# A change to a kernel

A Trainium2 kernel in raw Bass. Each change is traced through the code before it is run; then its result is given, and at the end why.

## The inputs

From the reference program:

~~~python
kernel_name = 'mk_perceiver_d1_seqx_r4_b5f116'
~~~

The reference program's inputs, by name, type and shape:

~~~text
x: float32 [2, 256, 256]
ctx_1024: float32 [2, 4096, 256]
mask_1x1xSxS2_bk0: bool [1, 1, 256, 4096]
L0_xattn_wq: float32 [256, 256]
L0_xattn_wk: float32 [256, 256]
L0_xattn_wv: float32 [256, 256]
L0_xattn_wo: float32 [256, 256]
L0_attn_Wq: float32 [256, 256]
L0_attn_bq: float32 [256]
L0_attn_Wk: float32 [256, 256]
L0_attn_bk: float32 [256]
L0_attn_Wv: float32 [256, 256]
L0_attn_bv: float32 [256]
L0_ffn_gate_w: float32 [256, 8]
L0_ffn_gate_up_w: float32 [8, 256, 1024]
L0_ffn_down_w: float32 [8, 512, 256]
~~~

## The kernel

This version passes the check below. Parts that the changes do not touch are left out, as marked.

~~~python
from contextlib import ExitStack
import concourse.bass as bass
from concourse import mybir
F32 = mybir.dt.float32
F32R = mybir.dt.float32r
BF16 = mybir.dt.bfloat16
I32 = mybir.dt.int32
U8 = mybir.dt.uint8
ALU = mybir.AluOpType
ACT = mybir.ActivationFunctionType
AX = mybir.AxisListType.X
P = 128
B, Q, E, S = 2, 256, 256, 4096
H, D = 16, 16
NH = B * H
T = B * Q // P
KIN = E // P
CK = 512
NC = S // CK
KT = S // P
UNITS = 8
UK = S // UNITS
UT = UK // P
STEPS = NH * UNITS
GROUP = 16
NE, F = 8, 512
FT = F // P
PARTS = 3
STACK = 6 * D
ROWS = STACK + PARTS
LEAD_A = 14
# ... lines 32 to 37 stand in the diff
LOADS = 6
def perceiver_block(nc, x, ctx_in, mask_q, mask_k, wq, wk, wv, wo, sq, bq, sk, bk, sv, bv, gate_w, up_w, down_w, out):
    k_parts = nc.dram_tensor("k_parts", (PARTS, NH, D, S), BF16, kind="Internal").ap()
    q_parts = nc.dram_tensor("q_parts", (PARTS, NH, D, Q), BF16, kind="Internal").ap()
    with ExitStack() as ctx:
        def sb(name, shape, dt=F32):
            return ctx.enter_context(nc.sbuf_tensor(name, shape, dt))
        def sem(name):
            return ctx.enter_context(nc.semaphore(name))
        V = sb("V", [P, NH, KT, D])
        qst = sb("qst", [P, SLOTS, Q], BF16)
        xs = sb("xs", [P, T, E])
        xn = sb("xn", [P, T, E])
# ... lines 51 to 56 stand in the diff
        ident = sb("ident", [P, P])
        ident_bf = sb("ident_bf", [P, P], BF16)
        fold = sb("fold", [P, 32])
        stats = sb("stats", [P, T, 6])
        mean_var = sb("mean_var", [P, T, 2])
        var_eps = sb("var_eps", [P, T])
        rstd = sb("rstd", [P, T])
        neg_half = sb("neg_half", [P, T])
        bias_qk = sb("bias_qk", [P, 2, KIN])
        bias_v = sb("bias_v", [1, E])
        ones_row = sb("ones_row", [1, P])
        group_bias = sb("group_bias", [P, P // GROUP, GROUP])
# ... lines 69 to 73 left out
        with ExitStack() as phase:
            def of_phase(name, shape, dt=F32):
                return phase.enter_context(nc.sbuf_tensor(name, shape, dt))
            ctx_raw = of_phase("ctx_raw", [P, 2, KIN, CK])
            ctx_high = of_phase("ctx_high", [P, 2, KIN, CK], F32R)
            ctx_low = of_phase("ctx_low", [P, 2, KIN, CK], F32R)
            kp = of_phase("kp", [P, 2, PARTS, CK], BF16)
            rest = of_phase("rest", [P, 2, CK])
            w_high = of_phase("w_high", [P, 2, KIN, E], F32R)
            w_low = of_phase("w_low", [P, 2, KIN, E], F32R)
        with ExitStack() as phase:
# ... lines 85 to 88 left out
            Vh = of_phase("Vh", [P, 2, KT, 32])
            unused = of_phase("unused", [P, 2, UK], BF16)
            kst_early = of_phase("kst_early", [P, 2, S], BF16)
            mask_bias = of_phase("mask_bias", [P, Q // P, S], BF16)
            mask_turned = of_phase("mask_turned", [P, len(PE_UNITS), UT, Q], BF16)
            mask_int = of_phase("mask_int", [P, len(POOL_UNITS), UT, Q], I32)
# ... lines 95 to 100 left out
        with ExitStack() as phase:
            def of_phase(name, shape, dt=F32):
                return phase.enter_context(nc.sbuf_tensor(name, shape, dt))
            xnT_high = of_phase("xnT_high", [P, KIN, B * Q], F32R)
            xnT_low = of_phase("xnT_low", [P, KIN, B * Q], F32R)
            up_high = of_phase("up_high", [P, 2, KIN, 2 * F], F32R)
            up_low = of_phase("up_low", [P, 2, KIN, 2 * F], F32R)
            down_high = of_phase("down_high", [P, 2, FT, E], F32R)
            down_low = of_phase("down_low", [P, 2, FT, E], F32R)
            hid_high = of_phase("hid_high", [P, 2, FT, B * Q], F32R)
            hid_low = of_phase("hid_low", [P, 2, FT, B * Q], F32R)
# ... lines 112 to 120 stand in the diff
        at = half
        q2T = V_flat[:, at:at + 1024].rearrange("p (a t) -> p a t", a=KIN)
        k2T = V_flat[:, at + 1024:at + 2048].rearrange("p (a t) -> p a t", a=KIN)
        v2 = V_flat[:, at + 2048:at + 3072].rearrange("p (t e) -> p t e", t=T)
        attn = V_flat[:, at + 3072:at + 4096].rearrange("p (t e) -> p t e", t=T)
        aT = V_flat[:, at + 4096:at + 5120].rearrange("p (t e) -> p t e", t=T)
        s2 = V_flat[:, at + 5120:at + 5632].rearrange("p (t k) -> p t k", t=T)
        p2 = V_flat[:, at + 5632:at + 6144].rearrange("p (t k) -> p t k", t=T)
        p2T = V_flat[:, at + 6144:at + 6656].rearrange("p (t k) -> p t k", t=T)
        silu = V_flat[:, at + 6656:at + 7680].rearrange("p (s t) -> p s t", s=2)
        hid = V_flat[:, at:at + 1024].rearrange("p (s t) -> p s t", s=2)
        ps_a = ctx.enter_context(nc.psum_tensor("ps_a", [P, 2, 512], F32))
        ps_b = ctx.enter_context(nc.psum_tensor("ps_b", [P, 2, 1024], F32))
        ps_v = ctx.enter_context(nc.psum_tensor("ps_v", [P, 512], F32))
        ps_m = ctx.enter_context(nc.psum_tensor("ps_m", [P, 512], F32))
        BANK = [ps_a[:, 0, :], ps_a[:, 1, :], ps_b[:, 0, 0:512], ps_b[:, 0, 512:1024],
                ps_b[:, 1, 0:512], ps_b[:, 1, 512:1024], ps_v[:, :], ps_m[:, :]]
        max_rows = ps_m[STACK:STACK + PARTS, 0:Q]
        o_cols = ps_m[:, Q:Q + 64].rearrange("p (t d) -> p t d", t=2)
        x_in, wq_in, wk_in, wv_in, wo_in, small_in = (sem(n) for n in ("x_in", "wq_in", "wk_in", "wv_in", "wo_in", "small_in"))
        mask_q_in, mask_k_in, self_in, out_done = (sem(n) for n in ("mask_q_in", "mask_k_in", "self_in", "out_done"))
        ctx_in_s = [sem(f"ctx_in{j}") for j in range(2)]
        k_out = [[sem(f"k_out{b}{e}") for e in range(2)] for b in range(B)]
        q_out = sem("q_out")
# ... lines 145 to 151 stand in the diff
        w_high_ready, w_split, ctx_high_ready, ctx_split = (sem(n) for n in ("w_high_ready", "w_split", "ctx_high_ready", "ctx_split"))
        k_rest = [sem(f"k_rest{j}") for j in range(2)]
        kl_ready = [sem(f"kl_ready{e}") for e in range(2)]
        v_stored = [sem(f"v_stored{j}") for j in range(2)]
        q_ps, q_high, q_split = sem("q_ps"), sem("q_high"), sem("q_split")
        a_ps, tiles_seen, a_max, chain, neg_ready, rows_ps, rows_ready = (sem(n) for n in ("a_ps", "tiles_seen", "a_max", "chain", "neg_ready", "rows_ps", "rows_ready"))
        b_ps, exp_done, pool_masked, pv_done, vh_ready = (sem(n) for n in ("b_ps", "exp_done", "pool_masked", "pv_done", "vh_ready"))
        oT_ready, o_ps, o_stored = sem("oT_ready"), sem("o_ps"), sem("o_stored")
        attn_ready, aT_ps, aT_ready, wo_ps = (sem(n) for n in ("attn_ready", "aT_ps", "aT_ready", "wo_ps"))
        qk2_ps, qk2_ready, v2_ps, v2_ready = (sem(n) for n in ("qk2_ps", "qk2_ready", "v2_ps", "v2_ready"))
        s2_ps, s2_ready, p2_ready, p2T_ps, p2T_ready, o2_ps = (sem(n) for n in ("s2_ps", "s2_ready", "p2_ready", "p2T_ps", "p2T_ready", "o2_ps"))
        gate_ps, gate_sub, gate_exp = sem("gate_ps"), sem("gate_sub"), sem("gate_exp")
        xnT_high_ready, xnT_split = sem("xnT_high_ready"), sem("xnT_split")
        up_high_ready, up_split, down_high_ready, down_split = (sem(n) for n in ("up_high_ready", "up_split", "down_high_ready", "down_split"))
# ... lines 166 to 171 stand in the diff
            for b in range(B):
                for e in range(2):
                    sp.sem_inc(k_out[b][e], 1)
            sp.dma_start(w_raw[:, 0], wk).then_inc(wk_in, 16)
            sp.dma_start(ctx_raw[:, 0], ctx_in[0]).then_inc(ctx_in_s[0], 16)
            sp.dma_start(w_raw[:, 1], wv).then_inc(wv_in, 16)
            sp.dma_start(ctx_raw[:, 1], ctx_in[1]).then_inc(ctx_in_s[1], 16)
            sp.dma_start(xs[:], x.rearrange("(t p) e -> p t e", p=P)).then_inc(x_in, 16)
            sp.dma_start(raw_k, mask_k.rearrange("(t p) q -> p t q", p=P)).then_inc(mask_k_in, 16)
            sp.dma_start(raw_q, mask_q.rearrange("(t p) k -> p t k", p=P)).then_inc(mask_q_in, 16)
            sp.dma_start(w_q[:], wq).then_inc(wq_in, 16)
            sp.dma_start(w_o[:], wo).then_inc(wo_in, 16)
            sp.dma_start(bias_qk[:, 0, :], bq).then_inc(small_in, 16)
# ... lines 185 to 198 stand in the diff
                sp.dma_start(kst[slot][80:96, :], k_parts[0, n]).then_inc(stack_in[slot], 16)
# ... lines 200 to 225 stand in the diff
            for n in range(2, SLOTS):
                load_stacks(n, n)
            with sp.Fori(0, NH // SLOTS - 1) as i:
                for slot in range(SLOTS):
                    n = sp.snap(i * SLOTS + (SLOTS + slot))
                    sp.wait_ge(b_ps, i * (SLOTS * UNITS) + (slot + 1) * UNITS)
                    load_stacks(n, slot)
# ... lines 233 to 236 left out
            sp.wait_ge(vh_ready, H)
# ... lines 238 to 253 left out
        def _(pool):
            for e in range(2):
                pool.sem_inc(kl_ready[e], 1)
            pool.memset(neg_half[:], -0.5).then_inc(pool_consts, 1)
            pool.memset(ident[:], 0.0).then_inc(pool_consts, 1)
            pool.memset(fold[:], 0.0).then_inc(pool_consts, 1)
            pool.memset(group_bias[:], 0.0).then_inc(pool_consts, 1)
            pool.wait_ge(pool_consts, 4)
            pool.affine_select(out=ident[:], in_=ident[:], compare_op=ALU.not_equal, fill=1.0, base=0,
                               pattern=[[-1, P]], channel_multiplier=1).then_inc(consts, 1)
# ... lines 264 to 274 stand in the diff
                                   pattern=[[-1, 32]], channel_multiplier=1).then_inc(pool_consts, 1)
                pool.wait_ge(pool_consts, 5 + g)
            pool.affine_select(out=group_bias[:], in_=group_bias[:], compare_op=ALU.is_ge, fill=-BIG, base=0,
                               pattern=[[-GROUP, P // GROUP], [0, GROUP]], channel_multiplier=1).then_inc(pool_consts, 1)
            pool.wait_ge(pool_consts, 9)
            pool.affine_select(out=group_bias[:], in_=group_bias[:], compare_op=ALU.is_ge, fill=-BIG, base=GROUP - 1,
                               pattern=[[GROUP, P // GROUP], [0, GROUP]], channel_multiplier=-1).then_inc(consts, 1)
# ... lines 282 to 300 stand in the diff
                        pool.wait_ge(exp_done, n * UNITS + (u + 1))
                        tile = probs[:, u % 4, :]
                        keep = mask_int[:, POOL_UNITS.index(u)].rearrange("p k q -> p (k q)")
                        pool.tensor_tensor(tile.bitcast(I32), tile.bitcast(I32), keep, ALU.mult).then_inc(pool_masked, 1)
            rstds(1)
            def low_weights(base, e):
                s = e % 2
                pool.wait_ge(up_high_ready, base + (e + 1))
                pool.tensor_tensor(up_low[:, s], up_sb[:, s], up_high[:, s].bitcast(F32), ALU.subtract).then_inc(up_split, 1)
                pool.wait_ge(down_high_ready, base + (e + 1))
                pool.tensor_tensor(down_low[:, s], down_sb[:, s], down_high[:, s].bitcast(F32),
                                   ALU.subtract).then_inc(down_split, 1)
            low_weights(0, 0)
            rstds(2)
            low_weights(0, 1)
            with pool.Fori(0, NE // 2 - 1) as i:
                for j in range(2):
                    low_weights(i * 2, j + 2)
        @block.scalar
# ... lines 320 to 365 stand in the diff
                act.wait_ge(b_ps, base + g + 1)
                if g >= 4:
                    act.wait_ge(pv_done, base + (g - 3))
                act.activation(probs[:, g % 4, :], ps_b[:, g % 2, :], ACT.Exp).then_inc(exp_done, 1)
            def copy_rows(base, n):
                act.wait_ge(rows_ps, base + n + 1)
                act.activation(qst[STACK:ROWS, n % SLOTS, :], max_rows, ACT.Copy).then_inc(rows_ready, 1)
            def copy_oT(base, n):
                act.wait_ge(pv_done, base * UNITS + UNITS * (n + 1))
                if n >= 2:
                    act.wait_ge(o_ps, base + (n - 1))
# ... lines 377 to 387 stand in the diff
                if s % UNITS == 4 and s // UNITS + 1 < NH:
                    copy_rows(heads, s // UNITS + 1)
                if s + LEAD_B < STEPS:
                    exp_unit(base, s + LEAD_B)
                if s % UNITS == 6 and s // UNITS + 1 < NH:
                    n = s // UNITS + 1
                    if n >= 2:
                        act.wait_ge(pv_done, base + UNITS * (n - 1))
                    copy_vh(heads + n, n % 2)
# ... lines 397 to 405 left out
            def high_up(base, e):
# ... lines 407 to 410 left out
                act.activation(up_high[:, s], up_sb[:, s], ACT.Copy).then_inc(up_high_ready, 1)
            def high_down(base, e):
# ... lines 413 to 416 left out
                act.activation(down_high[:, s], down_sb[:, s], ACT.Copy).then_inc(down_high_ready, 1)
            for t in range(T):
                act.wait_ge(aT_ps, t + 1)
                act.activation(aT[:, t, :], BANK[t][:, 0:E], ACT.Copy).then_inc(aT_ready, 1)
# ... lines 421 to 444 left out
            def gates(base, e):
                for f in range(FT):
                    act.wait_ge(up_ps, base * FT + (FT * e + f + 1))
                    act.activation(silu[:, f % 2, :], BANK[2 * (f % 2)], ACT.Silu).then_inc(silu_ready, 1)
                    act.wait_ge(hid_ready, base * FT + (FT * e + f + 1))
                    act.activation(hid_high[:, e % 2, f, :], hid[:, f % 2, :], ACT.Copy).then_inc(hid_high_ready, 1)
# ... lines 451 to 458 left out
        def _(dve):
            count = [0]
            def link(ins):
                count[0] += 1
                ins.then_inc(dve_own, 1)
                dve.wait_ge(dve_own, count[0])
            def mark(ins):
                count[0] += 1
                ins.then_inc(dve_own, 1)
            def layer_norm(n):
                for t in range(T):
                    mark(dve.bn_stats(stats[:, t, :], xs[:, t, :]))
                dve.wait_ge(dve_own, count[0])
                for t in range(T):
                    mark(dve.bn_aggr(mean_var[:, t, :], stats[:, t, :]))
                dve.wait_ge(dve_own, count[0])
                dve.tensor_scalar(var_eps[:], mean_var[:, :, 1], EPS, None, ALU.add).then_inc(var_ready, 1)
                dve.wait_ge(rstd_ready, n + 1)
                for t in range(T):
                    dve.tensor_scalar(xn[:, t, :], xs[:, t, :], mean_var[:, t, 0:1], rstd[:, t:t + 1],
                                      ALU.subtract, ALU.mult).then_inc(xn_ready, 1)
            for j in range(2):
# ... lines 481 to 545 stand in the diff
                    dve.wait_ge(a_ps, base * 2 + (2 * a + t + 1))
                    dve.sem_inc(tiles_seen, 1)
                    dve.tensor_tensor_reduce(unused[:, t, :], ps_a[:, t, :], mask_bias[:, t, u * UK:(u + 1) * UK],
                                             1.0, -BIG, ALU.add, ALU.max,
                                             unit_max[:, n % 2, t, u:u + 1]).then_inc(a_max, 1)
            def negate_max(heads, n):
# ... lines 552 to 556 left out
                dve.tensor_scalar(neg_parts[:, p, :, 0], head_max[:, p, :], -1.0, None, ALU.mult).then_inc(chain, 1)
                dve.wait_ge(chain, heads * 4 + (4 * n + 2))
                dve.scalar_tensor_tensor(neg_rest[:, p, :], head_max[:, p, :], -1.0, neg_parts[:, p, :, 0],
                                         ALU.mult, ALU.subtract).then_inc(chain, 1)
# ... lines 561 to 563 left out
                dve.tensor_tensor(neg_parts[:, p, :, 2], neg_rest[:, p, :], neg_parts[:, p, :, 1],
                                  ALU.subtract).then_inc(neg_ready, 1)
            def store_o(heads, n):
                dve.wait_ge(o_ps, heads + n + 1)
                dve.tensor_copy(O[:, heads + n, :, :], o_cols[:, :, 0:D + 1]).then_inc(o_stored, 1)
# ... lines 569 to 646 left out
            def hidden(base, e):
                for f in range(FT):
                    dve.wait_ge(silu_ready, base * FT + (FT * e + f + 1))
                    dve.tensor_tensor(hid[:, f % 2, :], silu[:, f % 2, :], BANK[2 * (f % 2) + 1],
                                      ALU.mult).then_inc(hid_ready, 1)
                    dve.wait_ge(hid_high_ready, base * FT + (FT * e + f + 1))
                    dve.tensor_tensor(hid_low[:, e % 2, f, :], hid[:, f % 2, :], hid_high[:, e % 2, f, :].bitcast(F32),
                                      ALU.subtract).then_inc(hid_split, 1)
            def add_expert(base, e):
                for t in range(T):
                    dve.wait_ge(down_ps, base * T + (T * e + t + 1))
                    dve.scalar_tensor_tensor(xs[:, t, :], BANK[4 + t][:, 0:E], wgt[:, base + e, t:t + 1],
                                             xs[:, t, :], ALU.mult, ALU.add).then_inc(summed, 1)
            dve.wait_ge(xnT_high_ready, 1)
            dve.tensor_tensor(xnT_low[:], xnT[:], xnT_high[:].bitcast(F32), ALU.subtract).then_inc(xnT_split, 1)
# ... lines 662 to 670 left out
        def _(pe):
            def transpose_xn(n, first_bank):
                for t in range(T):
                    pe.wait_ge(xn_ready, T * n + t + 1)
                    for a in range(KIN):
                        ins = pe.transpose(BANK[first_bank + t][:, a * P:(a + 1) * P], xn[:, t, a * P:(a + 1) * P],
                                           ident[:])
                    ins.then_inc(xnT_ps, 1)
            def product(out, high, low, to_high, to_low, start, stop):
# ... lines 680 to 721 stand in the diff
                if u == 0:
                    pe.wait_ge(stack_in[slot], base * (16 * LOADS // (SLOTS * UNITS)) + 16 * LOADS * (n // SLOTS + 1))
                for t in range(2):
                    if a >= 1:
                        pe.wait_ge(a_max, base * 2 + (2 * a + t - 1))
                    pe.matmul(ps_a[:, t, :], qst[0:STACK, slot, t * P:(t + 1) * P],
                              kst[slot][0:STACK, u * UK:(u + 1) * UK], start=True, stop=True).then_inc(a_ps, 1)
            def turn_max(heads, n):
# ... lines 730 to 732 left out
                for t in range(2):
                    ins = pe.matmul(ps_m[STACK:STACK + PARTS, t * P:(t + 1) * P], neg_parts[:, n % 2, t, 0:PARTS],
                                    ident_bf[:], start=True, stop=True)
                ins.then_inc(rows_ps, 1)
            def scores(base, heads, g):
                n, u = g // UNITS, g % UNITS
                slot = n % SLOTS
                if u == 0:
                    pe.wait_ge(rows_ready, heads + n + 1)
                    if slot >= 2:
                        pe.wait_ge(ones_set, 2)
# ... lines 744 to 750 left out
                for k in range(UT):
                    key = u * UK + k * P
                    ins = pe.matmul(ps_b[:, g % 2, k * Q:(k + 1) * Q], kst[slot][0:ROWS, key:key + P],
                                    qst[0:ROWS, slot, :], start=u not in PE_UNITS, stop=True,
                                    skip_group_check=u in PE_UNITS)
                ins.then_inc(b_ps, 1)
            def values(base, heads, g):
                n, u = g // UNITS, g % UNITS
                if u in POOL_UNITS:
                    masked = n * len(POOL_UNITS) + POOL_UNITS.index(u) + 1
                    pe.wait_ge(pool_masked, heads * len(POOL_UNITS) + masked)
# ... lines 762 to 767 left out
                for k in range(UT):
                    ins = pe.matmul(ps_v[32 * k:32 * k + 32, 0:Q], Vh[:, n % 2, u * UT + k, :],
                                    probs[:, g % 4, k * Q:(k + 1) * Q], start=(u == 0), stop=(u == UNITS - 1))
                ins.then_inc(pv_done, 1)
            def fold_o(heads, n):
                pe.wait_ge(oT_ready, heads + n + 1)
                for t in range(2):
                    ins = pe.matmul(o_cols[:, t, 0:D + 1], oT[:, n % 2, t * P:(t + 1) * P], fold[:, 0:D + 1],
                                    start=True, stop=True)
                ins.then_inc(o_ps, 1)
# ... lines 778 to 784 stand in the diff
                scores_for_max(0, a)
            turn_max(0, 0)
            for a in range(UNITS, LEAD_A):
                scores_for_max(0, a)
            for g in range(LEAD_B):
                scores(0, 0, g)
            def step(base, heads, s):
                n = s // UNITS
                if s + LEAD_A < STEPS:
                    scores_for_max(base, s + LEAD_A)
                if s % UNITS == 2 and s >= UNITS:
# ... lines 796 to 812 left out
            for t in range(T):
                pe.wait_ge(attn_ready, t + 1)
                for a in range(KIN):
                    ins = pe.transpose(BANK[t][:, a * P:(a + 1) * P], attn[:, t, a * P:(a + 1) * P], ident[:])
                ins.then_inc(aT_ps, 1)
            for t in range(T):
                pe.wait_ge(aT_ready, t + 1)
                for a in range(KIN):
                    ins = pe.matmul(BANK[4 + t][:, 0:E], aT[:, t, a * P:(a + 1) * P], w_o[:, a, :],
# ... lines 822 to 826 left out
            for m, w in enumerate((self_w[:, 0], self_w[:, 1])):
                for e in range(KIN):
                    for a in range(KIN):
                        ins = pe.matmul(BANK[4 + 2 * m + e], w[:, a, e * P:(e + 1) * P], xnT[:, a, :],
# ... lines 831 to 838 left out
            for t in range(T):
                for e in range(KIN):
                    ins = pe.matmul(BANK[4 + t][:, 0:P], q2T[:, e, t * P:(t + 1) * P], k2T[:, e, t * P:(t + 1) * P],
# ... lines 842 to 852 left out
            for t in range(T):
                for a in range(KIN):
                    ins = pe.matmul(ps_m[:, t * NE:(t + 1) * NE], xnT[:, a, t * P:(t + 1) * P], w_g[:, a, :],
                                    start=(a == 0), stop=(a == KIN - 1))
            ins.then_inc(gate_ps, 1)
            def up(base, e):
                pe.wait_ge(up_split, base + (e + 1))
                for f in range(FT):
                    if e or f >= 2:
                        pe.wait_ge(hid_ready, base * FT + (FT * e + f - 1))
                    for m in range(2):
                        for a in range(KIN):
                            col = m * F + f * P
                            ins = product(BANK[2 * (f % 2) + m], up_high[:, e % 2, a, col:col + P],
                                          up_low[:, e % 2, a, col:col + P], xnT_high[:, a, :], xnT_low[:, a, :],
                                          a == 0, a == KIN - 1)
                    ins.then_inc(up_ps, 1)
            def down(base, e):
# ... lines 871 to 873 left out
                for t in range(T):
                    for f in range(FT):
                        cols = slice(t * P, (t + 1) * P)
                        ins = product(BANK[4 + t][:, 0:E], hid_high[:, e % 2, f, cols], hid_low[:, e % 2, f, cols],
                                      down_high[:, e % 2, f, :], down_low[:, e % 2, f, :], f == 0, f == FT - 1)
                    ins.then_inc(down_ps, 1)
# ... lines 880 to 889 left out
def kernel(x, ctx_1024, mask_1x1xSxS2_bk0, L0_xattn_wq, L0_xattn_wk, L0_xattn_wv, L0_xattn_wo, L0_attn_Wq,
           L0_attn_bq, L0_attn_Wk, L0_attn_bk, L0_attn_Wv, L0_attn_bv, L0_ffn_gate_w, L0_ffn_gate_up_w,
           L0_ffn_down_w):
    import numpy as np
    import concourse.bacc as bacc
    from concourse.bass_utils import run_bass_kernel_spmd
# ... lines 896 to 905 stand in the diff
        "gate_w": L0_ffn_gate_w, "up_w": ups, "down_w": L0_ffn_down_w,
    }
    arrays = {name: np.ascontiguousarray(a) for name, a in arrays.items()}
    nc = bacc.Bacc("TRN2", target_bir_lowering=False, num_devices=1)
    args = {name: nc.dram_tensor(name, a.shape, mybir.dt.from_np(a.dtype), kind="ExternalInput").ap()
            for name, a in arrays.items()}
    out = nc.dram_tensor("out", (B * Q, E), F32, kind="ExternalOutput").ap()
    perceiver_block(nc, out=out, **args)
    got = run_bass_kernel_spmd(nc, [arrays], core_ids=[0])
    return got.results[0]["out"].reshape(B, Q, E)
~~~

## The check

Each version is built for the chip and then run in the instruction-level simulator with its race detector on. The run must end, and the outputs must be finite and agree with the reference within bounds. A version can fail by a data race, a semaphore race, a deadlock, NaN or inf, wrong values, a read of memory that it has not written, or a refusal by the build. The simulator fills memory that was never written with NaN and refuses most reads of bytes that still belong to an earlier tile.

## Change 1, to the kernel above

~~~diff
--- before.py
+++ after.py
@@ -32,6 +32,7 @@
 LEAD_B = 3
 PE_UNITS = (1, 4, 6)
 POOL_UNITS = tuple(u for u in range(UNITS) if u not in PE_UNITS)
+MASK_SLICE = len(POOL_UNITS) * UT * Q // NC
 BIG = 3.0e38
 EPS = 1e-5
 SLOTS = 4
@@ -51,6 +52,7 @@
         xnT = sb("xnT", [P, KIN, B * Q])
         w_q = sb("w_q", [P, KIN, E])
         w_o = sb("w_o", [P, KIN, E])
+        qp = sb("qp", [P, PARTS, KIN, B * Q], BF16)
         O = sb("O", [P, NH, Q // P, D + 1])
         norm = sb("norm", [P, NH, Q // P])
         any_kept = sb("any_kept", [P, NH, Q // P])
@@ -112,9 +114,10 @@
         V_flat = V[:].rearrange("p h k d -> p (h k d)")
         half = H * KT * D
         w_raw = V_flat[:, half:half + 2 * KIN * E].rearrange("p (w a n) -> p w a n", w=2, a=KIN)
-        qp = V_flat[:, half + 1024:half + 2560].bitcast(BF16).rearrange("p (a e t) -> p a e t", a=PARTS, e=KIN)
         raw_q = V_flat[:, half + 2560:half + 4608].bitcast(U8).rearrange("p (t k) -> p t k", t=Q // P)
         raw_k = V_flat[:, half + 4608:half + 6656].bitcast(U8).rearrange("p (k q) -> p k q", k=KT)
+        raw_k_flat = V_flat[:, half + 4608:half + 6656].bitcast(U8)
+        mask_int_flat = mask_int[:].rearrange("p u k q -> p (u k q)")
         up_sb = V_flat[:, 0:2 * KIN * 2 * F].rearrange("p (s a n) -> p s a n", s=2, a=KIN)
         down_sb = V_flat[:, 4096:4096 + 2 * FT * E].rearrange("p (s a n) -> p s a n", s=2, a=FT)
         self_w = V_flat[:, 6144:6144 + 3 * KIN * E].rearrange("p (w a n) -> p w a n", w=3, a=KIN)
@@ -145,7 +148,7 @@
         stack_in = [sem(f"stack_in{j}") for j in range(SLOTS)]
         up_in = [sem(f"up_in{j}") for j in range(2)]
         down_in = [sem(f"down_in{j}") for j in range(2)]
-        pool_consts, dve_consts, consts, ones_set, dve_own = (sem(n) for n in ("pool_consts", "dve_consts", "consts", "ones_set", "dve_own"))
+        pool_consts, vh_set, consts, ones_set, dve_own = (sem(n) for n in ("pool_consts", "vh_set", "consts", "ones_set", "dve_own"))
         var_ready, rstd_ready, xn_ready, xnT_ps, xnT_ready = (sem(n) for n in ("var_ready", "rstd_ready", "xn_ready", "xnT_ps", "xnT_ready"))
         masks_ready = sem("masks_ready")
         k_ps, kh_ready, km_ready, v_ps = (sem(n) for n in ("k_ps", "kh_ready", "km_ready", "v_ps"))
@@ -166,6 +169,19 @@
         up_ps, silu_ready, hid_ready, hid_high_ready, hid_split, down_ps, summed = (sem(n) for n in (
             "up_ps", "silu_ready", "hid_ready", "hid_high_ready", "hid_split", "down_ps", "summed"))
         block = ctx.enter_context(nc.Block())
+        def all_chunks(eng, chunk, after_first, after_q):
+            with eng.Fori(0, NC // 2) as i:
+                for c in range(2):
+                    chunk(c, i)
+            after_first()
+            for c in range(NC, NC + 2):
+                chunk(c, 0)
+            after_q()
+            with eng.Fori(0, NC // 2 - 2) as i:
+                for c in range(NC + 2, NC + 4):
+                    chunk(c, i)
+            for c in range(2 * NC - 2, 2 * NC):
+                chunk(c, 0)
         FIRST, LAST = UNITS, STEPS - 3 * UNITS
         @block.sync
         def _(sp):
@@ -185,14 +201,15 @@
             sp.dma_start(bias_qk[:, 1, :], bk).then_inc(small_in, 16)
             sp.dma_start(bias_v[:], bv.rearrange("(o e) -> o e", o=1)).then_inc(small_in, 16)
             sp.dma_start(w_g[:], gate_w.rearrange("(a p) n -> p a n", p=P)).then_inc(small_in, 16)
-            def store_k(b, i, j):
+            def serve_chunk(c, i):
+                b, j = c // NC, c % 2
+                if c < 2 * NC - 2:
+                    sp.wait_ge(ctx_split, i * 2 + (c + 1))
+                    sp.dma_start(ctx_raw[:, j], ctx_in[i * 2 + (c + 2)]).then_inc(ctx_in_s[j], 16)
                 for e in range(2):
-                    sp.wait_ge(kl_ready[e], i * 2 + (NC * b + j + 2))
+                    sp.wait_ge(kl_ready[e], i * 2 + (c + 2))
                     rows = k_parts[:, b * H + e * 8:b * H + e * 8 + 8].rearrange("a h d k -> (h d) a k")
-                    sp.dma_start(rows[:, :, bass.ds((i * 2 + j) * CK, CK)], kp[:, e]).then_inc(k_out[b][e], 16)
-            def load_chunk(b, i, j):
-                sp.wait_ge(ctx_split, i * 2 + (NC * b + j + 1))
-                sp.dma_start(ctx_raw[:, j], ctx_in[i * 2 + (NC * b + j + 2)]).then_inc(ctx_in_s[j], 16)
+                    sp.dma_start(rows[:, :, bass.ds(i * (2 * CK) + (c % NC) * CK, CK)], kp[:, e]).then_inc(k_out[b][e], 16)
             def load_stacks(n, slot):
                 sp.dma_start(kst[slot][0:48, :], k_parts[0:3, n]).then_inc(stack_in[slot], 16)
                 sp.dma_start(kst[slot][48:80, :], k_parts[0:2, n]).then_inc(stack_in[slot], 16)
@@ -200,26 +217,18 @@
                 sp.dma_start(qst[0:48, slot, :], q_parts[0:1, n].broadcast_to([3, D, Q])).then_inc(stack_in[slot], 16)
                 sp.dma_start(qst[48:80, slot, :], q_parts[1:2, n].broadcast_to([2, D, Q])).then_inc(stack_in[slot], 16)
                 sp.dma_start(qst[80:96, slot, :], q_parts[2, n]).then_inc(stack_in[slot], 16)
-            with sp.Fori(0, NC // 2) as i:
-                for j in range(2):
-                    load_chunk(0, i, j)
-                    store_k(0, i, j)
-            for e in range(KIN):
-                sp.wait_ge(q_split, e + 1)
-                for a in range(PARTS):
-                    to = q_parts[a].rearrange("(b h) d q -> (h d) b q", b=B)[e * P:(e + 1) * P]
-                    sp.dma_start(to, qp[:, a, e, :].rearrange("p (b q) -> p b q", b=B)).then_inc(q_out, 16)
-            sp.wait_ge(q_out, 16 * PARTS * KIN)
-            for e in range(2):
-                sp.wait_ge(k_out[0][e], 16 * NC + 1)
-            for n in range(2):
-                load_stacks(n, n)
-            with sp.Fori(0, NC // 2 - 1) as i:
-                for j in range(2):
-                    load_chunk(1, i, j)
-                    store_k(1, i, j)
-            for j in range(2):
-                store_k(1, NC // 2 - 1, j)
+            def serve_q():
+                for e in range(KIN):
+                    sp.wait_ge(q_split, e + 1)
+                    for a in range(PARTS):
+                        to = q_parts[a].rearrange("(b h) d q -> (h d) b q", b=B)[e * P:(e + 1) * P]
+                        sp.dma_start(to, qp[:, a, e, :].rearrange("p (b q) -> p b q", b=B)).then_inc(q_out, 16)
+                sp.wait_ge(q_out, 16 * PARTS * KIN)
+                for e in range(2):
+                    sp.wait_ge(k_out[0][e], 16 * NC + 1)
+                for n in range(2):
+                    load_stacks(n, n)
+            all_chunks(sp, serve_chunk, lambda: None, serve_q)
             sp.wait_ge(v_ps, 2 * B * NC)
             for e in range(2):
                 sp.wait_ge(k_out[1][e], 16 * NC + 1)
@@ -264,11 +273,6 @@
             def rstds(n):
                 pool.wait_ge(var_ready, n + 1)
                 pool.tensor_tensor(rstd[:], var_eps[:], neg_half[:], ALU.pow).then_inc(rstd_ready, 1)
-            pool.wait_ge(mask_k_in, 16)
-            for u in POOL_UNITS:
-                ins = pool.tensor_scalar(mask_int[:, POOL_UNITS.index(u)], raw_k[:, u * UT:(u + 1) * UT, :], 1.0, None,
-                                         ALU.mult)
-            ins.then_inc(masks_ready, 1)
             rstds(0)
             for g in range(4):
                 pool.affine_select(out=fold[:], in_=fold[:], compare_op=ALU.not_equal, fill=1.0, base=-32 * g,
@@ -282,19 +286,21 @@
             pool.wait_ge(consts, 3)
             pool.memset(kst_early[STACK:ROWS, :, :], 1.0).then_inc(ones_set, 1)
             pool.wait_ge(ones_set, 1)
-            for b in range(B):
-                with pool.Fori(0, NC // 2) as i:
-                    for j in range(2):
-                        for e in range(2):
-                            pool.wait_ge(km_ready, i * 4 + (2 * NC * b + 2 * j + e + 1))
-                            pool.tensor_tensor(kp[:, e, 2, :], rest[:, e, :], kp[:, e, 1, :],
-                                               ALU.subtract).then_inc(kl_ready[e], 1)
+            with pool.Fori(0, B * NC) as c:
+                for e in range(2):
+                    pool.wait_ge(km_ready, c * 2 + (e + 1))
+                    pool.tensor_tensor(kp[:, e, 2, :], rest[:, e, :], kp[:, e, 1, :], ALU.subtract).then_inc(kl_ready[e], 1)
             pool.wait_ge(v_ps, 2 * B * NC)
             for e in range(2):
+                pool.wait_ge(kl_ready[e], B * NC + 1)
                 pool.wait_ge(k_out[1][e], 16 * NC + 1)
+            pool.memset(Vh[:], 0.0).then_inc(vh_set, 1)
+            pool.wait_ge(vh_set, 1)
+            pool.memset(Vh[:, :, :, D:D + 1], 1.0).then_inc(vh_set, 1)
+            pool.wait_ge(vh_set, 2)
             pool.memset(kst_late[STACK:ROWS, :, :], 1.0).then_inc(ones_set, 1)
             pool.wait_ge(ones_set, 2)
-            pool.wait_ge(masks_ready, 2 + NC)
+            pool.wait_ge(masks_ready, 2 * NC + 1)
             with pool.Fori(0, NH) as n:
                 for u in range(UNITS):
                     if u in POOL_UNITS:
@@ -320,46 +326,50 @@
         def _(act):
             act.wait_ge(consts, 1)
             act.activation(ident_bf[:], ident[:], ACT.Copy).then_inc(consts, 1)
-            def high_chunk(c, i, j):
+            def high_chunk(c, i):
+                j = c % 2
                 act.wait_ge(ctx_in_s[j], i * 16 + 16 * (c // 2 + 1))
                 act.activation(ctx_high[:, j], ctx_raw[:, j], ACT.Copy).then_inc(ctx_high_ready, 1)
-            def split_k(b, i, j, split_next):
+            def split_k(c, i):
+                b, j = c // NC, c % 2
                 for e in range(2):
-                    act.wait_ge(k_ps, i * 4 + (2 * NC * b + 2 * j + e + 1))
-                    act.wait_ge(k_out[b][e], i * 32 + (16 * j + 1))
+                    act.wait_ge(k_ps, i * 4 + (2 * c + e + 1))
+                    act.wait_ge(k_out[b][e], i * 32 + (16 * (c % NC) + 1))
                     act.activation(kp[:, e, 0, :], BANK[2 * j + e], ACT.Copy).then_inc(kh_ready, 1)
                 for e in range(2):
-                    act.wait_ge(k_rest[j], i * 2 + (NC * b + e + 2))
+                    act.wait_ge(k_rest[j], i * 2 + (2 * (c // 2) + e + 2))
                     act.activation(kp[:, e, 1, :], rest[:, e, :], ACT.Copy).then_inc(km_ready, 1)
-                if split_next:
-                    act.wait_ge(v_ps, i * 4 + 2 * (NC * b + j + 1))
-                    high_chunk(NC * b + j + 2, i, j)
+                if b == 0:
+                    part = bass.ds(i * (2 * MASK_SLICE) + c * MASK_SLICE, MASK_SLICE)
+                    act.activation(mask_int_flat[:, part], raw_k_flat[:, bass.ds(
+                        i * (2 * MASK_SLICE) + (c * MASK_SLICE + len(PE_UNITS) * UT * Q), MASK_SLICE)],
+                        ACT.Copy).then_inc(masks_ready, 1)
+                if c < 2 * NC - 2:
+                    act.wait_ge(v_ps, i * 4 + 2 * (c + 1))
+                    high_chunk(c + 2, i)
             for w, arrived in enumerate((wk_in, wv_in)):
                 act.wait_ge(arrived, 16)
                 act.activation(w_high[:, w], w_raw[:, w], ACT.Copy).then_inc(w_high_ready, 1)
-                high_chunk(w, 0, w)
-            with act.Fori(0, NC // 2) as i:
-                for j in range(2):
-                    split_k(0, i, j, True)
+                high_chunk(w, 0)
+            act.wait_ge(mask_k_in, 16)
+            def turn_x():
+                for k in range(T // 2):
+                    act.wait_ge(xnT_ps, 2 * (k + 1))
+                    act.activation(xnT[:, :, k * 2 * P:(k + 1) * 2 * P].rearrange("p a (t q) -> p t a q", t=2),
+                                   BANK[6 + k].rearrange("p (t a q) -> p t a q", t=2, a=KIN), ACT.Copy).then_inc(xnT_ready, 2)
+            def high_q():
+                for e in range(KIN):
+                    act.wait_ge(q_ps, e + 1)
+                    act.activation(qp[:, 0, e, :], BANK[6 + e], ACT.Copy, scale=float(D) ** -0.5).then_inc(q_high, 1)
+                for e in range(2):
+                    act.wait_ge(k_out[0][e], 16 * NC + 1)
+            all_chunks(act, split_k, turn_x, high_q)
             def copy_xnT(n, first_bank):
                 for t in range(T):
                     act.wait_ge(xnT_ps, T * n + t + 1)
                     act.activation(xnT[:, :, t * P:(t + 1) * P],
                                    BANK[first_bank + t][:, 0:E].rearrange("p (a q) -> p a q", a=KIN),
                                    ACT.Copy).then_inc(xnT_ready, 1)
-            copy_xnT(0, 0)
-            for e in range(KIN):
-                act.wait_ge(q_ps, e + 1)
-                if e == 0:
-                    act.wait_ge(k_out[0][0], 16 * NC + 1)
-                act.activation(qp[:, 0, e, :], BANK[4 + e], ACT.Copy, scale=float(D) ** -0.5).then_inc(q_high, 1)
-            for e in range(2):
-                act.wait_ge(k_out[0][e], 16 * NC + 1)
-            with act.Fori(0, NC // 2 - 1) as i:
-                for j in range(2):
-                    split_k(1, i, j, True)
-            for j in range(2):
-                split_k(1, NC // 2 - 1, j, False)
             def copy_vh(n, p):
                 act.activation(Vh[:, p, :, 0:D], V[:, n], ACT.Copy).then_inc(vh_ready, 1)
             def exp_unit(base, g):
@@ -377,11 +387,14 @@
                 act.activation(oT[:, n % 2, :], ps_v[:, 0:Q], ACT.Copy).then_inc(oT_ready, 1)
             for b in range(2):
                 act.wait_ge(v_stored[b], 2 * NC + 1)
-            act.wait_ge(dve_consts, 2)
-            copy_vh(0, 0)
+            for e in range(2):
+                act.wait_ge(kl_ready[e], B * NC + 1)
+                act.wait_ge(k_out[1][e], 16 * NC + 1)
             copy_rows(0, 0)
             for g in range(LEAD_B):
                 exp_unit(0, g)
+            act.wait_ge(vh_set, 2)
+            copy_vh(0, 0)
             def step(base, heads, s):
                 if s % UNITS == 0 and s > 0:
                     copy_oT(heads, s // UNITS - 1)
@@ -481,65 +494,53 @@
                 dve.sem_inc(k_rest[j], 1)
                 dve.sem_inc(v_stored[j], 1)
             dve.sem_inc(summed, 1)
-            def low_chunk(c, i, j):
+            def low_chunk(c, i):
                 dve.wait_ge(ctx_high_ready, i * 2 + (c + 1))
-                dve.tensor_tensor(ctx_low[:, j], ctx_raw[:, j], ctx_high[:, j].bitcast(F32),
+                dve.tensor_tensor(ctx_low[:, c % 2], ctx_raw[:, c % 2], ctx_high[:, c % 2].bitcast(F32),
                                   ALU.subtract).then_inc(ctx_split, 1)
-            def store_kv(b, i, j, split_next):
+            def store_kv(c, i):
+                b, j = c // NC, c % 2
                 for e in range(2):
-                    dve.wait_ge(kh_ready, i * 4 + (2 * NC * b + 2 * j + e + 1))
-                    dve.wait_ge(kl_ready[e], i * 2 + (NC * b + j + 1))
+                    dve.wait_ge(kh_ready, i * 4 + (2 * c + e + 1))
+                    dve.wait_ge(kl_ready[e], i * 2 + (c + 1))
                     dve.tensor_tensor(rest[:, e, :], BANK[2 * j + e], kp[:, e, 0, :],
                                       ALU.subtract).then_inc(k_rest[j], 1)
                 for v in range(2):
-                    dve.wait_ge(v_ps, i * 4 + (2 * NC * b + 2 * j + v + 1))
-                    to = V[:, b * H:(b + 1) * H, bass.ds(i * 8 + (4 * j + 2 * v), 2), :]
+                    dve.wait_ge(v_ps, i * 4 + (2 * c + v + 1))
+                    to = V[:, b * H:(b + 1) * H, bass.ds(i * 8 + (4 * (c % NC) + 2 * v), 2), :]
                     dve.tensor_copy(to, BANK[4 + 2 * j + v].rearrange("p (k h d) -> p h k d", k=2, h=H)
                                     ).then_inc(v_stored[j], 1)
-                if split_next:
-                    low_chunk(NC * b + j + 2, i, j)
+                if c < 2 * NC - 2:
+                    low_chunk(c + 2, i)
+                if b == 0:
+                    keys = bass.ds(i * (2 * CK) + c * CK, CK)
+                    dve.tensor_scalar(mask_bias[:, :, keys], raw_q[:, :, keys], BIG, -BIG, ALU.mult,
+                                      ALU.add).then_inc(masks_ready, 1)
             for w in range(2):
                 dve.wait_ge(w_high_ready, w + 1)
                 dve.tensor_tensor(w_low[:, w], w_raw[:, w], w_high[:, w].bitcast(F32), ALU.subtract).then_inc(w_split, 1)
-                low_chunk(w, 0, w)
+                low_chunk(w, 0)
             dve.wait_ge(x_in, 16)
             layer_norm(0)
             dve.wait_ge(mask_k_in, 16)
             for u in PE_UNITS:
-                ins = dve.tensor_scalar(mask_turned[:, PE_UNITS.index(u)], raw_k[:, u * UT:(u + 1) * UT, :], BIG, -BIG,
+                ins = dve.tensor_scalar(mask_turned[:, PE_UNITS.index(u)], raw_k[:, PE_UNITS.index(u) * UT:(PE_UNITS.index(u) + 1) * UT, :], BIG, -BIG,
                                         ALU.mult, ALU.add)
             ins.then_inc(masks_ready, 1)
             dve.wait_ge(mask_q_in, 16)
-            with dve.Fori(0, NC // 2) as i:
-                for j in range(2):
-                    store_kv(0, i, j, True)
-                    keys = bass.ds((i * 2 + j) * CK, CK)
-                    dve.tensor_scalar(mask_bias[:, :, keys], raw_q[:, :, keys], BIG, -BIG, ALU.mult,
-                                      ALU.add).then_inc(masks_ready, 1)
-            for e in range(KIN):
-                dve.wait_ge(q_high, e + 1)
-                dve.wait_ge(kl_ready[e], NC + 1)
-                rest_q = rest[:, e, :]
-                link(dve.scalar_tensor_tensor(rest_q, BANK[4 + e], float(D) ** -0.5, qp[:, 0, e, :],
-                                              ALU.mult, ALU.subtract))
-                link(dve.tensor_copy(qp[:, 1, e, :], rest_q))
-                dve.tensor_tensor(qp[:, 2, e, :], rest_q, qp[:, 1, e, :], ALU.subtract).then_inc(q_split, 1)
+            def split_q():
+                for e in range(KIN):
+                    dve.wait_ge(q_high, e + 1)
+                    rest_q = xn[:, 2 * e:2 * e + 2, :].rearrange("p t e -> p (t e)")
+                    link(dve.scalar_tensor_tensor(rest_q, BANK[6 + e], float(D) ** -0.5, qp[:, 0, e, :],
+                                                  ALU.mult, ALU.subtract))
+                    link(dve.tensor_copy(qp[:, 1, e, :], rest_q))
+                    dve.tensor_tensor(qp[:, 2, e, :], rest_q, qp[:, 1, e, :], ALU.subtract).then_inc(q_split, 1)
+            all_chunks(dve, store_kv, lambda: dve.wait_ge(masks_ready, 2 * NC + 1), split_q)
             for n in range(NE):
                 ins = dve.memset(rank[:, n:n + 1], float(NE - n))
             mark(ins)
             mark(dve.memset(ones_row[:], 1.0))
-            dve.wait_ge(q_out, 16 * PARTS * KIN)
-            with dve.Fori(0, NC // 2 - 1) as i:
-                for j in range(2):
-                    store_kv(1, i, j, True)
-            for j in range(2):
-                store_kv(1, NC // 2 - 1, j, False)
-            for e in range(2):
-                dve.wait_ge(kl_ready[e], B * NC + 1)
-                dve.wait_ge(k_out[1][e], 16 * NC + 1)
-            dve.memset(Vh[:], 0.0).then_inc(dve_consts, 1)
-            dve.wait_ge(dve_consts, 1)
-            dve.memset(Vh[:, :, :, D:D + 1], 1.0).then_inc(dve_consts, 1)
             def maxima(base, a):
                 u, n = a % UNITS, a // UNITS
                 for t in range(2):
@@ -680,42 +681,43 @@
                 pe.matmul(out, high, to_high, start=start, stop=False)
                 pe.matmul(out, high, to_low, start=False, stop=False)
                 return pe.matmul(out, low, to_high, start=False, stop=stop)
-            def project_kv(b):
-                with pe.Fori(0, NC // 2) as i:
-                    for j in range(2):
-                        pe.wait_ge(ctx_split, i * 2 + (NC * b + j + 1))
-                        pe.wait_ge(k_rest[j], i * 2 + (NC * b + 1))
-                        for e in range(2):
-                            for a in range(KIN):
-                                cols = slice(e * P, (e + 1) * P)
-                                ins = product(BANK[2 * j + e], w_high[:, 0, a, cols], w_low[:, 0, a, cols],
-                                              ctx_high[:, j, a, :], ctx_low[:, j, a, :], a == 0, a == KIN - 1)
-                            ins.then_inc(k_ps, 1)
-                        pe.wait_ge(v_stored[j], i * 2 + (NC * b + 1))
-                        for v in range(2):
-                            for k in range(2):
-                                for a in range(KIN):
-                                    keys = slice((2 * v + k) * P, (2 * v + k + 1) * P)
-                                    ins = product(BANK[4 + 2 * j + v][:, k * E:(k + 1) * E],
-                                                  ctx_high[:, j, a, keys], ctx_low[:, j, a, keys],
-                                                  w_high[:, 1, a, :], w_low[:, 1, a, :], a == 0, a == KIN - 1)
-                            ins.then_inc(v_ps, 1)
+            def project_kv(c, i):
+                j = c % 2
+                pe.wait_ge(ctx_split, i * 2 + (c + 1))
+                pe.wait_ge(k_rest[j], i * 2 + (2 * (c // 2) + 1))
+                for e in range(2):
+                    for a in range(KIN):
+                        cols = slice(e * P, (e + 1) * P)
+                        ins = product(BANK[2 * j + e], w_high[:, 0, a, cols], w_low[:, 0, a, cols],
+                                      ctx_high[:, j, a, :], ctx_low[:, j, a, :], a == 0, a == KIN - 1)
+                    ins.then_inc(k_ps, 1)
+                pe.wait_ge(v_stored[j], i * 2 + (2 * (c // 2) + 1))
+                for v in range(2):
+                    for k in range(2):
+                        for a in range(KIN):
+                            keys = slice((2 * v + k) * P, (2 * v + k + 1) * P)
+                            ins = product(BANK[4 + 2 * j + v][:, k * E:(k + 1) * E],
+                                          ctx_high[:, j, a, keys], ctx_low[:, j, a, keys],
+                                          w_high[:, 1, a, :], w_low[:, 1, a, :], a == 0, a == KIN - 1)
+                    ins.then_inc(v_ps, 1)
+            def turn_x():
+                for t in range(T):
+                    pe.wait_ge(xn_ready, t + 1)
+                    for a in range(KIN):
+                        at = ((t % 2) * KIN + a) * P
+                        ins = pe.transpose(BANK[6 + t // 2][:, at:at + P], xn[:, t, a * P:(a + 1) * P], ident[:])
+                    ins.then_inc(xnT_ps, 1)
+            def project_q():
+                pe.wait_ge(wq_in, 16)
+                pe.wait_ge(xnT_ready, T)
+                for e in range(KIN):
+                    for a in range(KIN):
+                        ins = pe.matmul(BANK[6 + e], w_q[:, a, e * P:(e + 1) * P], xnT[:, a, :],
+                                        start=(a == 0), stop=(a == KIN - 1))
+                    ins.then_inc(q_ps, 1)
             pe.wait_ge(w_split, 2)
             pe.wait_ge(consts, 1)
-            project_kv(0)
-            for j in range(2):
-                pe.wait_ge(k_rest[j], NC + 1)
-                pe.wait_ge(v_stored[j], NC + 1)
-            transpose_xn(0, 0)
-            pe.wait_ge(wq_in, 16)
-            pe.wait_ge(xnT_ready, T)
-            for e in range(KIN):
-                for a in range(KIN):
-                    ins = pe.matmul(BANK[4 + e], w_q[:, a, e * P:(e + 1) * P], xnT[:, a, :],
-                                    start=(a == 0), stop=(a == KIN - 1))
-                ins.then_inc(q_ps, 1)
-            pe.wait_ge(q_split, KIN)
-            project_kv(1)
+            all_chunks(pe, project_kv, turn_x, project_q)
             def scores_for_max(base, a):
                 n, u = a // UNITS, a % UNITS
                 slot = n % SLOTS
@@ -778,7 +780,7 @@
             for j in range(2):
                 pe.wait_ge(k_rest[j], B * NC + 1)
                 pe.wait_ge(v_stored[j], B * NC + 1)
-            pe.wait_ge(masks_ready, 2 + NC)
+            pe.wait_ge(masks_ready, 2 * NC + 1)
             pe.wait_ge(consts, 3)
             pe.wait_ge(ones_set, 1)
             for a in range(UNITS):
@@ -896,10 +898,12 @@
     def turned(w):
         return np.asarray(w).T.reshape(KIN, P, E).transpose(1, 0, 2)
     mask = np.asarray(mask_1x1xSxS2_bk0).reshape(Q, S)
+    units = mask.T.reshape(UNITS, UK, Q)
+    turned_mask = np.concatenate([units[u] for u in PE_UNITS + POOL_UNITS])
     chunks = np.asarray(ctx_1024).reshape(B * NC, CK, KIN, P).transpose(0, 3, 2, 1)
     ups = np.asarray(L0_ffn_gate_up_w).reshape(NE, KIN, P, 2 * F).transpose(0, 2, 1, 3)
     arrays = {
-        "x": np.asarray(x).reshape(B * Q, E), "ctx_in": chunks, "mask_q": mask, "mask_k": mask.T,
+        "x": np.asarray(x).reshape(B * Q, E), "ctx_in": chunks, "mask_q": mask, "mask_k": turned_mask,
         "wq": turned(L0_xattn_wq), "wk": turned(L0_xattn_wk), "wv": turned(L0_xattn_wv), "wo": turned(L0_xattn_wo),
         "sq": turned(L0_attn_Wq), "bq": np.asarray(L0_attn_bq).reshape(KIN, P).T, "sk": turned(L0_attn_Wk), "bk": np.asarray(L0_attn_bk).reshape(KIN, P).T,
         "sv": turned(L0_attn_Wv), "bv": L0_attn_bv,
~~~

### Trace

1. The diff in order, with NC=8, B=2, T=4, KIN=2.
 - `MASK_SLICE` = 5*4*256/8 = 640 is new.
 - `qp` becomes its own SBUF tensor, 3*2*512*2 = 6144 bytes per partition. The view inside V goes. `raw_k_flat` and `mask_int_flat` are added.
 - `dve_consts` becomes `vh_set`, and `all_chunks` is added.
 - sync: `serve_chunk` and `serve_q` replace the load and store loops.
 - pool: the `mask_int` conversion leaves; kp part 2 runs as one loop; the `Vh` memsets arrive; `masks_ready` is awaited at 17.
 - scalar: `split_k(c, i)` with mask slices, `turn_x`, `high_q`, reading BANK 6 and 7.
 - vector: `store_kv(c, i)`, `split_q` with `xn` as scratch, reading BANK 6 and 7.
 - tensor: `project_kv(c, i)`, `turn_x`, `project_q`, writing BANK 6 and 7; the waits between the batches are removed.
 - host: `turned_mask` reorders the key units.

2. Does `all_chunks` visit each chunk once? The first loop runs i=0..3 with c=0,1, giving chunks 0..7. Then 8 and 9 run with i=0. The second loop, i=0..1 with c=10,11, gives 10..13, and the tail gives 14 and 15. Sixteen chunks; this closes.

3. Do mask indices and counts agree? Scalar writes 640 elements per chunk of batch 0: the last starts at 7*640=4480 and ends at 5120 = 5*4*256, the size of `mask_int`. The source offset is 3*4*256=3072, ending at 8192, the length of `raw_k_flat` (2048 fp32 as bytes). The host order `PE_UNITS + POOL_UNITS` matches, and `mask_turned` reads units 0..2. `masks_ready` gets 1 (mask_turned) + 8 (scalar) + 8 (vector) = 17 = `2 * NC + 1`. Every wait asks for the full total, so the two incrementing engines leave no ambiguity. Vector awaits 17 before chunk 8 stores into the V half holding `raw_k` and `raw_q`. Closed.

4. Do the chunk semaphores hold? For tensor at chunk 7 (c=1, i=3): `ctx_split` >= 8; `k_rest[1]` >= 3*2+1 = 7. `k_rest[j]` starts at 1 and gains 2 per own-parity chunk, so 7 means chunks 1, 3 and 5 are done. At chunk 8: `ctx_split` >= 9, made by `low_chunk(8)` in chunk 6. At chunk 15: `k_rest[1]` >= 2*7+1 = 15, seven earlier odd chunks. Pool's `c * 2 + (e + 1)` and sync's `i * 2 + (c + 2)` follow the same counts. No cycle shows here.

5. Who clears `Vh`? Pool waits `v_ps` 32, `kl_ready` 17 and `k_out[1]` 129, then memsets twice with `vh_set` between. Scalar awaits `vh_set` 2 before `copy_vh(0, 0)`. The allocation lines 85-88 are left out, so which bytes these share is not visible. `qp` is filled by scalar and vector before `q_split` lets sync send it. A full space sum cannot be formed.

6. Operand forms: `turn_x` on scalar reads a full bank as [P, t, a, q] and writes `xnT` in the same three free dims. Tensor places tile t at ((t%2)*2+a)*128 in BANK 6+t//2, which agrees with that view. `xnT_ready` rises by 2 twice, reaching T. The `xn` scratch is written after `q_high`, which follows `q_ps`, which follows the transposes. Legal and ordered.

7. BANK 6 and 7 have another user: `project_kv` writes V into `BANK[4 + 2 * j + v]`, so odd chunks use 6 and 7. Are chunk 7's V values copied out before `turn_x` overwrites them? Tensor's waits in chunk 7 include `pe.wait_ge(v_stored[j], i * 2 + (2 * (c // 2) + 1))`, which is 7: chunks 1, 3 and 5 only. It then issues V matmuls into 6 and 7 with `v_ps`. The next instructions are in `turn_x`: `pe.wait_ge(xn_ready, t + 1)` and a transpose into BANK 6.

8. Could `xn_ready` supply the missing order? Vector runs `layer_norm(0)` before its chunk loop, so `xn_ready` reaches 4 before any V copy. It says nothing about chunk 7. The removed block held `pe.wait_ge(k_rest[j], NC + 1)` and `pe.wait_ge(v_stored[j], NC + 1)` before `transpose_xn`; nothing in the new tensor path replaces the V wait. Vector's `tensor_copy(to, BANK[4 + 2 * j + v]...)` waits for `v_ps` and reads the very bank the transpose writes. In-order matmuls on tensor order only its own writes, not that reader. The Trainium skill's PSUM page says a TensorE write and a VectorE read of one bank and quadrant at once is an unarbitrated collision; a semaphore must separate them. Here none does.

9. The next handovers of the pair. Tensor's chunk 9 writes V to 6 and 7 after `ctx_split` 10, `k_rest[1]` 9 and `v_stored[1]` 9. All can be met by work on chunk 7, while scalar's `turn_x` copy comes after its chunk 7. So that read too can be overwritten.

10. Then `project_q` waits `wq_in` and `xnT_ready` 4 before writing BANK 6. `xnT_ready` comes from scalar before its chunk 8, so chunk 9's V copy is not covered. Finally chunk 11 waits `ctx_split` 12 and `v_stored[1]` 11, both made by vector in chunk 9 before `split_q`; the old `pe.wait_ge(q_split, KIN)` is gone. Vector's read of the q bank is therefore also unordered against chunk 11.

11. Could the race end as a hang or a build refusal first? The semaphore counts still progress in steps 3 to 6, and no illegal operand was found. The unprinted allocation leaves a small space doubt. The first fault met is after chunk 7: transposes into BANK 6 and 7 against vector's V copies, unordered on every schedule, and the later handovers repeat it. The forecast is a data race in PSUM, with wrong V values as its consequence.

Verdict before the run: it fails with a data race (chance of passing: 3 in 100).

### Result

The version failed with a data race.

~~~text
PsumBankConflict: PSUM bank conflict (core 0): DVE READ(ps_v) and the earlier PE WRITE(ps_v) both use PSUM bank 6, partitions 0-31, and nothing orders them: the earlier instruction is PE instruction #292 and engine DVE is only synchronized with PE instructions through #276.
Prior Instruction I-2486 :  PE Matmult out=[dt.float32@ps_v_set+384:[[512, 128], [1, 128]]] in=[dt.float32@ident_set:[[128, 128], [1, 128]], dt.float32@xn_set+384:[[1024, 128], [1, 128]]] start_tensor_calc=True stop_tensor_calc=True is_transpose=True tile_size=(128, 128) tile_position=(0, 0)  update:S[xnT_ps]++1
Current Instruction I-1389 : DVE TensorCopy out=[dt.float32@V_set:R[DVE_tmp_1396][[16384, 128], [512, 16], [1, 32]]] in=[dt.float32@ps_v_set:[[512, 128], [16, 16], [256, 2], [1, 16]]]  update:S[v_stored1]++1
~~~

## Trying a fix

Steps 7 and 8 found it: PE #292 is `turn_x`'s transpose into `ps_v`, unordered against DVE's chunk 7 copy. Handovers of steps 9 and 10 need waits too. Likewise, scalar's chunk 8 overwrites `kp` before its late `k_out[0]` wait covers chunk 7's store.

~~~diff
--- before.py
+++ after.py
@@ -354,4 +354,6 @@
             act.wait_ge(mask_k_in, 16)
             def turn_x():
+                for e in range(2):
+                    act.wait_ge(k_out[0][e], 16 * NC + 1)
                 for k in range(T // 2):
                     act.wait_ge(xnT_ps, 2 * (k + 1))
@@ -362,6 +364,4 @@
                     act.wait_ge(q_ps, e + 1)
                     act.activation(qp[:, 0, e, :], BANK[6 + e], ACT.Copy, scale=float(D) ** -0.5).then_inc(q_high, 1)
-                for e in range(2):
-                    act.wait_ge(k_out[0][e], 16 * NC + 1)
             all_chunks(act, split_k, turn_x, high_q)
             def copy_xnT(n, first_bank):
@@ -702,4 +702,5 @@
                     ins.then_inc(v_ps, 1)
             def turn_x():
+                pe.wait_ge(v_stored[1], NC + 1)
                 for t in range(T):
                     pe.wait_ge(xn_ready, t + 1)
@@ -708,7 +709,8 @@
                         ins = pe.transpose(BANK[6 + t // 2][:, at:at + P], xn[:, t, a * P:(a + 1) * P], ident[:])
                     ins.then_inc(xnT_ps, 1)
+                pe.wait_ge(xnT_ready, T)
             def project_q():
                 pe.wait_ge(wq_in, 16)
-                pe.wait_ge(xnT_ready, T)
+                pe.wait_ge(v_stored[1], NC + 3)
                 for e in range(KIN):
                     for a in range(KIN):
@@ -716,4 +718,5 @@
                                         start=(a == 0), stop=(a == KIN - 1))
                     ins.then_inc(q_ps, 1)
+                pe.wait_ge(q_split, KIN)
             pe.wait_ge(w_split, 2)
             pe.wait_ge(consts, 1)
~~~

`v_stored[1]` reaches 9 after chunk 7 and 11 after chunk 9; `xnT_ready` 4 and `q_split` 2 close the other two handovers. The moved `k_out[0]` wait, 129, protects `kp` from chunk 8. Each awaited event depends only on tensor work issued before the wait, so no cycle appears. No memory is added. The remaining risk is a hidden overlap between the phases, whose first allocations are left out. Chance of passing: 84 in 100.

The patched version passed the check.

The pass bears out the waits as a set, which cure the fault; no run tested one alone or showed the `kp` overwrite, and the patched version was not run on a chip. More order is added than needed: `xnT_ready` and `q_split` hold back chunks 8 and 10, whose V uses banks 4 and 5. The change's banks, chunk loops and mask slices stay; part of its overlap between the batches goes.

## Why change 1 failed

A bank passes to a new writer only after its last reader, and a wait counted for an earlier trip does not cover the last trip. The older code held `pe.wait_ge(v_stored[j], NC + 1)` before `transpose_xn`.

The PSUM page of the Trainium skill, cited in step 8, settles that hardware does not arbitrate this pair. The chip is exposed to a collision, or to V values overwritten before they are copied; this was not run.

The trace in hindsight. The forecast was right. Steps 7 and 8 decided it. Recounted, the 640-element slices, 17 `masks_ready`, `k_rest[1]` 7 at chunk 7 and 15 at chunk 15 hold.

The failing run stopped before the later handovers of steps 9 and 10; the patched version orders them with waits on tensor. Step 4 checked the chunk counts but not the store that reads `kp`: at chunk 8, `k_out[1][e]` 1 is already met and says nothing of chunk 7's store. By the code that is a second fault, which no run showed.

Step 5's space doubt is settled, since the failing version was built and ran. That step rested on left-out allocation lines.

To carry over. When a phase between two loops is moved onto PSUM banks that the loop itself uses, check that the loop's last reads of those banks are ordered before the phase's first writes there, and the phase's last reads before the loop's next writes, since a wait on an earlier trip's count does not cover the last trip.
